# A change to a kernel

A Trainium2 kernel in raw Bass. Each change is traced through the code before it is run; then its result is given, and at the end why.

## The inputs

From the reference program:

~~~python
kernel_name = 'mk_seq_postln_d2_jaxref_r8_c44c4c'
~~~

The reference program's inputs, by name, type and shape:

~~~text
L0_attn_x: float32 [4, 512, 128]
L0_attn_Wq: float32 [128, 512]
L0_attn_Wkv: float32 [128, 1024]
L0_attn_Wout: float32 [512, 128]
L0_attn_lambda_q1: float32 [32]
L0_attn_lambda_k1: float32 [32]
L0_attn_lambda_q2: float32 [32]
L0_attn_lambda_k2: float32 [32]
L0_attn_gamma: float32 [64]
L0_ffn_input_patterns: float32 [1024, 128]
L0_ffn_process_input_weights: float32 [512, 1024]
L0_ffn_process_values: float32 [512, 64]
L0_ffn_output_input_weights: float32 [1024, 64]
L0_ffn_output_patterns: float32 [1024, 128]
L1_attn_W_in: float32 [128, 384]
L1_attn_b_in: float32 [384]
L1_attn_W_out: float32 [128, 128]
L1_attn_b_out: float32 [128]
L1_attn_gamma: float32 [128]
L1_attn_beta: float32 [128]
L1_ffn_router_w: float32 [8, 128]
L1_ffn_w_fc: float32 [8, 512, 128]
L1_ffn_w_proj: float32 [8, 128, 512]
L1_ffn_shared_fc: float32 [512, 128]
L1_ffn_shared_proj: float32 [128, 512]
~~~

## The kernel

This version passes the check below. Parts that the changes do not touch are left out, as marked.

~~~python
from contextlib import ExitStack
import math
import numpy as np
import concourse.bass as bass
from concourse import mybir
F32 = mybir.dt.float32
F16 = mybir.dt.float16
ALU = mybir.AluOpType
ACT = mybir.ActivationFunctionType
AX = mybir.AxisListType
P = 128
D = 128
# ... lines 13 to 23 left out
SROWS = 96
# ... lines 25 to 74 left out
def attention0(nc, M):
    A, PS = Plan0(), M.PS
# ... lines 77 to 83 left out
    with ctx:
# ... lines 85 to 108 left out
        def stack(a, g, i):
            return a[0:SROWS, 4 * (g % 4) + i, :]
# ... lines 111 to 116 left out
        def _(sp):
# ... lines 118 to 126 left out
            def load(g):
# ... lines 128 to 130 left out
                for dst, src in ((M.Qs, M.q0_dram), (M.Ks, M.k0_dram)):
                    sp.dma_start(dst[0:SROWS, 4 * (g % 4):4 * (g % 4) + 4, :], src[g]).then_inc(stack_in[g % 4], 16)
# ... lines 133 to 141 left out
        def _(pool):
            nc.gpsimd.memset(M.s1[:], 1.0).then_inc(s_set, 1)
        @block.tensor
        def _(pe):
# ... lines 146 to 174 left out
            def scores(n):
# ... lines 176 to 179 left out
                for half in range(2):
                    mm = pe.matmul(PS[:, bank + half, :], stack(M.Qs, g, 2 * j + half)[:, qt * P:(qt + 1) * P],
                                   stack(M.Ks, g, 2 * j + half), start=True, stop=True)
# ... lines 183 to 215 left out
        def _(act):
# ... lines 217 to 263 left out
        def _(dve):
# ... lines 265 to 359 left out
def attention1(nc, M):
    A, PS = Plan1(), M.PS
# ... lines 362 to 366 left out
    with ctx:
# ... lines 368 to 391 left out
        def _(sp):
# ... lines 393 to 429 left out
        def _(pool):
# ... lines 431 to 472 left out
        def _(pe):
# ... lines 474 to 561 left out
        def _(act):
# ... lines 563 to 604 left out
        def _(dve):
# ... lines 606 to 646 left out
def l0_output(nc, M):
    PS = M.PS
# ... lines 649 to 653 left out
    with ctx:
# ... lines 655 to 677 left out
        def _(sp):
# ... lines 679 to 685 left out
        def _(dve):
# ... lines 687 to 719 left out
        def _(act):
# ... lines 721 to 762 left out
        def _(pe):
# ... lines 764 to 829 left out
                for n in range(NTI):
                    i = b * NTI + n
                    if i >= 2:
                        pe.wait_ge(gelu, i - 1)
                    pe.matmul(PS[:, i % 2, :], M.patT[:, n * P:(n + 1) * P], M.xT[:, b * S:(b + 1) * S],
                              start=True, stop=True).then_inc(acts, 1)
def layernorm(nc, dve, link, M, first, n, var, std, count, out=None, done=None):
    def src(t):
        return M.x[:, first + t, :]
    out = src if out is None else out
    for t in range(n):
        ins = nc.vector.bn_stats(M.stats[:, t, :], src(t))
    link(ins)
    for t in range(n):
        ins = nc.vector.bn_aggr(M.mv[:, t, :], M.stats[:, t, :])
    ins.then_inc(var, 1)
    dve.wait_ge(std, count)
    link(nc.vector.reciprocal(M.rstd[:, 0:n], M.std[:, 0:n]))
    for t in range(n):
        ins = nc.vector.tensor_scalar(out(t), src(t), M.mv[:, t, 0:1], M.rstd[:, t:t + 1], ALU.subtract, ALU.mult)
    if done is None:
        link(ins)
    else:
        ins.then_inc(done, 1)
def ffn(nc, M):
    PS = M.PS
    NTI, NTP, NTO = N_IN // P, N_PROC // P, N_OUT // P
    NC = 2 * NX
    LV, CD = 8, 15
    ctx = ExitStack()
    def sem(name):
        return ctx.enter_context(nc.semaphore(f"ffn_{name}"))
    with ctx:
        own = sem("own")
        zeroed = sem("zeroed")
        compared = sem("compared")
        counted = sem("counted")
        equal = sem("equal")
        greater = sem("greater")
        ranked = sem("ranked")
        rep = sem("rep")
        part = sem("part")
        part_c = sem("part_c")
        lin = sem("lin")
        lin_g = sem("lin_g")
        pmax = sem("pmax")
        pexp = sem("pexp")
        prow = sem("prow")
        repT = sem("repT")
        repT_c = sem("repT_c")
        agg = sem("agg")
        agg_c = sem("agg_c")
        lin3 = sem("lin3")
        act3 = sem("act3")
        res = sem("res")
        res_c = sem("res_c")
        spreadb = sem("spread")
        var = sem("var")
        std = sem("std")
        std_z = sem("std_z")
        xn = sem("xn")
        xnT = sem("xnT")
        xnT_c = sem("xnT_c")
        w_in = [sem(f"w_in{i}") for i in range(M.NSTAGE)]
        w_hi = sem("w_hi")
        w_lo = sem("w_lo")
        l1_in = sem("l1_in")
        block = ctx.enter_context(nc.Block())
        @block.sync
        def _(sp):
            for c in range(NC):
                if c == M.NSTAGE:
                    M.load_l1(sp, l1_in)
                if c >= M.NSTAGE:
                    sp.wait_ge(w_lo, c - M.NSTAGE + 1)
                M.load_chunk(sp, c).then_inc(w_in[c % M.NSTAGE], 16)
            sp.wait_ge(l1_in, 16 * M.n_l1)
        @block.gpsimd
        def _(pool):
            nc.gpsimd.memset(M.colb[:], 0.0).then_inc(zeroed, 1)
# ... lines 910 to 915 stand in the diff
                    for n in range(NTI):
# ... lines 917 to 922 stand in the diff
                pe.matmul(out, M.tri16, M.eq16[:], start=True, stop=False, skip_group_check=True)
                for n in range(NTI - 1):
                    pe.matmul(out[:, n + 1:NTI], M.ones16, M.eq16[:, n:n + 1].broadcast_to([P, NTI - 1 - n, B]),
                              start=False, stop=False, skip_group_check=True)
                pe.wait_ge(greater, i)
                pe.matmul(out, M.ones16, M.gts[:].rearrange("p (o b) -> p o b", o=1).broadcast_to([P, NTI, B]),
                          start=False, stop=True, skip_group_check=True).then_inc(ranked, 1)
            count(0)
            rank(1)
            pe.wait_ge(rep, 1)
            for n in range(NTI):
                j = n % 4
                mm = pe.matmul(PS[32 * j:32 * j + 32, 0, :], M.colb[:, n, :], M.piwT[:, n, :], start=(n < 4), stop=(n >= 4),
                               skip_group_check=True)
# ... lines 937 to 942 stand in the diff
            mm.then_inc(repT, 1)
            pe.wait_ge(repT_c, 1)
            for n in range(NTP):
                mm = pe.matmul(PS[0:D_PV, 7, 0:B], M.pv[:, n, :], M.colp[:, n * B:(n + 1) * B],
                               start=(n == 0), stop=(n == NTP - 1))
            mm.then_inc(agg, 1)
            pe.wait_ge(agg_c, 1)
            for n in range(NTO):
                mm = pe.matmul(PS[:, 2, n * B:(n + 1) * B], M.oiwT[0:D_PV, n * P:(n + 1) * P], M.aggT[:], start=True, stop=True)
            mm.then_inc(lin3, 1)
            count(LV)
            rank(2)
            pe.wait_ge(rep, 2)
            for n in range(NTO):
                j = n % 4
                mm = pe.matmul(PS[32 * j:32 * j + 32, 3, 0:D], M.colb[:, n, :], M.opat[:, n, :], start=(n < 4), stop=(n >= 4),
                               skip_group_check=True)
            mm.then_inc(res, 1)
            pe.wait_ge(res_c, 1)
            for b in range(B):
                pe.matmul(PS[:, (7, 0, 1, 2)[b], 0:D], M.sel[:, b * P:(b + 1) * P], M.res[:], start=True, stop=True)\
                  .then_inc(spreadb, 1)
            for b in range(B):
                pe.wait_ge(xn, b + 1)
                if b >= 2:
                    pe.wait_ge(xnT_c, b - 1)
                for t in range(TPB):
                    mm = pe.transpose(PS[:, 4 + b % 2, t * P:(t + 1) * P], M.xn[b % 2][:, t, :], M.ident[:])
                mm.then_inc(xnT, 1)
        @block.scalar
        def _(act):
            def high(first, last):
                for c in range(first, last):
                    act.wait_ge(w_in[c % M.NSTAGE], 16 * (c // M.NSTAGE + 1))
                    nc.scalar.activation(M.wh[:, c, :], M.wst[:, c % M.NSTAGE, :], ACT.Copy, scale=WSCALE).then_inc(w_hi, 1)
            high(0, 8)
            act.wait_ge(part, 1)
            nc.scalar.activation(M.lins[:], PS[:, 0, :], ACT.Copy).then_inc(part_c, 1)
            act.wait_ge(lin, 1)
            nc.scalar.activation(M.rowa[:], PS[0:B, 1, :], ACT.Gelu).then_inc(lin_g, 1)
            high(8, 10)
            act.wait_ge(pmax, 1)
            nc.scalar.activation(M.rowb[:], M.rowa[:], ACT.Exp, bias=M.tops[:, 8:9]).then_inc(pexp, 1)
            nc.scalar.activation(M.idle[:, 0:1], M.eps[:, 0:1], ACT.Gelu)
            high(10, 14)
            act.wait_ge(repT, 1)
            nc.scalar.activation(M.colp[:], PS[:, 6, 0:NTP * B], ACT.Copy).then_inc(repT_c, 1)
            act.wait_ge(agg, 1)
            nc.scalar.activation(M.aggT[:], PS[0:D_PV, 7, 0:B], ACT.Copy).then_inc(agg_c, 1)
            act.wait_ge(lin3, 1)
            nc.scalar.activation(M.act3[:].rearrange("p n b -> p (n b)"), PS[:, 2, 0:NTO * B], ACT.Gelu).then_inc(act3, 1)
            high(14, NC)
            nc.scalar.activation(M.idle[:, 1:2], M.eps[:, 0:1], ACT.Sqrt)
            act.wait_ge(res, 1)
            nc.scalar.activation(M.res[:], PS[:, 3, 0:D], ACT.Copy).then_inc(res_c, 1)
            def root(b):
                act.wait_ge(var, b + 1)
                if b == 0:
                    act.wait_ge(zeroed, 2)
                tiles = slice(TPB * b, TPB * (b + 1))
                nc.scalar.activation(M.std[:, tiles], M.mv[:, tiles, 1], ACT.Sqrt, scale=1.0 + EPS_LN, bias=M.eps2[:, 0:1])\
                  .then_inc(std, 1)
            def take(b):
                act.wait_ge(xnT, b + 1)
                nc.scalar.activation(M.xT[:, b * S:(b + 1) * S], PS[:, 4 + b % 2, :], ACT.Identity,
                                     scale=M.gb1[:, 0:1], bias=M.gb1[:, 1:2]).then_inc(xnT_c, 1)
            root(0)
            root(1)
            for b in range(B):
                take(b)
                if b + 2 < B:
                    root(b + 2)
                if b + 3 == B:
                    nc.scalar.activation(M.stdz[:], M.mv[:, :, 1], ACT.Sqrt, bias=M.eps[:, 0:1]).then_inc(std_z, 1)
        @block.vector
        def _(dve):
            link = Links(dve, own)
            def low(c):
                if c < NC:
                    dve.wait_ge(w_hi, c + 1)
# ... lines 1023 to 1126 left out
def l1_output(nc, M):
    PS = M.PS
# ... lines 1129 to 1131 left out
    with ctx:
# ... lines 1133 to 1151 left out
        def _(pe):
# ... lines 1153 to 1195 left out
        def _(act):
# ... lines 1197 to 1217 left out
        def _(dve):
# ... lines 1219 to 1269 left out
def moe(nc, M):
    PS = M.PS
# ... lines 1272 to 1278 left out
    with ctx:
# ... lines 1280 to 1294 left out
        def _(pe):
# ... lines 1296 to 1330 left out
        def _(act):
# ... lines 1332 to 1350 left out
        def _(pool):
# ... lines 1352 to 1356 left out
        def _(dve):
# ... lines 1358 to 1414 left out
        def _(sp):
# ... lines 1416 to 1427 left out
def build(nc, I, out, debug=None):
    M = Memory()
    M.out_dram = out
    with ExitStack() as ctx:
# ... lines 1432 to 1435 left out
        M.PS = ctx.enter_context(nc.psum_tensor("PS", [P, 8, BANK], F32))
        M.q0_dram = dram("q0_scratch", [4 * B, SROWS, 4, S], F16)
        M.k0_dram = dram("k0_scratch", [4 * B, SROWS, 4, S], F16)
        M.q1_dram = dram("q1_scratch", [B, 4, 32, 4, S], F16)
        M.k1_dram = dram("k1_scratch", [B, 4, 32, 4, S], F16)
        M.x_dram, M.xT_dram = I["x"], I["xT"]
        M.gamma0_dram, M.Wout_dram, M.blk_dram, M.spread_dram = I["gamma0"], I["Wout"], I["blk"], I["spread"]
        M.x = sb("x_tokens", [P, NT, D])
        M.xT = sb("x_transposed", [P, T])
        M.ident = sb("ident", [P, P])
        M.eps = sb("eps", [P, 1])
        M.stats = sb("stats", [P, NT, 6])
        M.mv = sb("mv", [P, NT, 2])
        M.std = sb("std", [P, NT])
        M.rstd = sb("rstd", [P, NT])
        M.Qs = sb("q_stack", [P, NQK, S], F16)
        M.Ks = sb("k_stack", [P, NQK, S], F16)
        M.Pr = sb("exp_ring", [P, PRING, S])
        M.qk = sb("qk_parts", [P, 2, 4, 2, S], F16)
        M.V = sb("V", [P, 4, 512])
        M.Vn = sb("V_next", [P, 4, 512])
        M.negm = sb("neg_max", [P, 2, 16])
        M.mrow = [sb(f"max_row{i}", [16, P], F16) for i in range(2)]
        M.actsum = sb("actsum", [P, N_IN // P, B])
        M.ffn_in = ctx.enter_context(nc.semaphore("ffn_in"))
        M.piwT = M.qk[:].rearrange("p h a b c -> p (h a b c)").bitcast(F32).rearrange("p (n c) -> p n c", c=N_PROC)
        with ExitStack() as l0:
# ... lines 1463 to 1495 left out
            M.ones16, M.tri16 = (vv[:, 1920 + 64 * i:1984 + 64 * i].bitcast(F16) for i in range(2))
# ... lines 1497 to 1507 left out
        with ExitStack() as l1:
# ... lines 1509 to 1562 left out
            with ExitStack() as l1a:
# ... lines 1564 to 1566 left out
                with ExitStack() as at:
# ... lines 1568 to 1570 left out
                    M.Q1, M.K1 = ([a[:].rearrange("p a b -> p (a b)")[:, 2048 * n:2048 * (n + 1)].rearrange("p (w t) -> p w t", w=4)
                                   for n in range(2)] for a in (M.Qs, M.Ks))
# ... lines 1573 to 1683 left out
~~~

## The check

Each version is built for the chip and then run in the instruction-level simulator with its race detector on. The run must end, and the outputs must be finite and agree with the reference within bounds. A version can fail by a data race, a semaphore race, a deadlock, NaN or inf, wrong values, a read of memory that it has not written, or a refusal by the build. The simulator fills memory that was never written with NaN and refuses most reads of bytes that still belong to an earlier tile. The race detector takes semaphore waits and drains, with what follows from them, as order. Queue order serves between TensorE's matmuls and transposes, except in the row-tile case below; on another engine it does not order a compute instruction's write after an earlier compute instruction's read, whatever the distance. It also counts as data races, when nothing orders them, two engines on one PSUM bank and 32-partition quadrant, reads included; two matmuls from different row tiles of one tiling mode into one bank and quadrant; and two Pool instructions in which different Q7 cores both read or both write the same 16 partitions, the cores being counted from each operand's start partition. A wait on an engine's compute instruction covers its earlier compute instructions. Most reads of SBUF or PSUM bytes last written under another tensor's name are refused, padding included.

## Change 1, to the kernel above

~~~diff
--- before.py
+++ after.py
@@ -910,6 +910,9 @@
             nc.gpsimd.memset(M.eps2[:], EPS_LN * EPS_LN).then_inc(zeroed, 1)
         @block.tensor
         def _(pe):
+            def idle_work(n):
+                for _ in range(n):
+                    pe.matmul(PS[:, 6, :], M.ones16[0:SROWS], M.Ks[0:SROWS, 0, :], start=True, stop=True)
             def count(base):
                 for l in range(LV):
                     pe.wait_ge(compared, base + l + 1)
@@ -917,6 +920,7 @@
                         mm = pe.matmul(PS[:, 4, 0:B * CD], M.ones16, M.cmp[:, n].rearrange("p b c -> p (b c)"),
                                        start=(n == 0), stop=(n == NTI - 1))
                     mm.then_inc(counted, 1)
+                    idle_work(4)
             def rank(i):
                 pe.wait_ge(equal, i)
                 out = PS[:, 5, 0:NTI * B].rearrange("p (n b) -> p n b", b=B)
@@ -937,6 +941,7 @@
             mm.then_inc(part, 1)
             pe.wait_ge(part_c, 1)
             pe.matmul(PS[0:B, 1, :], M.sum4, M.lins[:], start=True, stop=True).then_inc(lin, 1)
+            idle_work(36)
             pe.wait_ge(prow, 1)
             for n in range(NTP):
                 mm = pe.transpose(PS[:, 6, n * B:(n + 1) * B], M.rowb[:, n * P:(n + 1) * P], M.ident[0:B, 0:B])
~~~

### Trace

1. The hunks, in order.
 - Hunk 1 defines `idle_work(n)`: n matmuls into `PS[:, 6, :]`, stationary `M.ones16[0:SROWS]`, moving `M.Ks[0:SROWS, 0, :]`, each `start=True, stop=True`, with no semaphore.
 - Hunk 2 calls `idle_work(4)` after each `counted` increment: 8 levels in each of `count(0)` and `count(LV)`, so 64 matmuls in all.
 - Hunk 3 calls `idle_work(36)` between the `lin` increment and `pe.wait_ge(prow, 1)`.
 - No allocation, tag or semaphore count changes.

2. Are the operands legal? `M.ones16` is `vv[:, 1920:1984].bitcast(F16)`: 64 fp32 columns become 128 fp16 columns. Rows 0:96 give a [96, 128] stationary operand. `M.Ks` is `[P, NQK, S]` F16, so the moving operand is [96, S]. `scores` already sends `stack(M.Ks, ...)`, which is `a[0:SROWS, 4 * (g % 4) + i, :]`, whole into `PS[:, bank + half, :]`, so S equals one bank row. Both operands are fp16, both start at partition 0, and the contraction is 96 on each side. The output is 128 partitions by one bank in fp32. The Trainium skill's PSUM page limits a matmul output to one bank, and this fills exactly one. Legal.

3. Who wrote the bytes read? For `Ks`, `load(g)` does `sp.dma_start(dst[0:SROWS, 4 * (g % 4):..., :], src[g])`. With g = 0, 4, 8, ... this fills slots 0 to 3, rows 0 to 95, under the name `k_stack`. Index 0 and rows 0:96 lie wholly inside that; rows 96 to 127, which this load does not write, are avoided by `SROWS`. `scores` consumes these stacks in attention0. For `ones16`, the first idle call follows `count` matmuls that read all 128 rows of `M.ones16` for level 0, so it was ready by then; `rank(1)` and `rank(2)` read it again later, so it must keep its contents through `idle_work(36)`.

4. Can something overwrite `Ks` slot 0 during ffn? The printed views on that tensor are `M.K1`, made under `l1a` for the next layer; slot 0 lies inside `K1`. Printed ffn DMAs are `M.load_chunk` into staging (`M.wst` is what ACT reads) and `M.load_l1`. The bodies of both, and the other aliases in lines 1463 to 1495 and 1509 to 1683, are left out. `piwT` shows that old attention buffers do get reused (`M.qk`), but no printed line puts anything in `Ks` here. This stays a residual doubt.

5. Bank 6 during `count(0)`: is there another user? Printed ffn users of banks: 4 for counts, 5 for ranks, 0 for `part`, 1 for `lin`, 6 for the `rowb` transposes, 7, 2, 3, then (7, 0, 1, 2) and 4 + b % 2. The only printed reader of bank 6 is ACT: `PS[:, 6, 0:NTP * B]` after `act.wait_ge(repT, 1)`. At level 0 nothing has been put there by ffn, and PE first waits `compared >= 1`. DVE lines 1023 to 1126 are left out; the printed bank map gives DVE nothing to fetch from bank 6.

6. `idle_work(36)` against the transposes: both write bank 6 from TensorE. The TensorE page states that matmuls start and complete in program order, so all 36 land before `mm = pe.transpose(PS[:, 6, n * B:(n + 1) * B], ...)`. Is the row tiling different? The transpose contracts B rows from partition 0, the idle matmul 96 rows from partition 0: they are not different row tiles of one tiling mode. The transposes replace columns 0:NTP*B, and ACT reads just those. Old sums remain only beyond them.

7. Does a later idle matmul hit bank 6 while ACT reads it? After the `repT` increment PE does `pe.wait_ge(repT_c, 1)`, and ACT attaches `repT_c` to the read itself. `count(LV)` comes after that and after `agg_c` and `lin3`, so the 32 second-round matmuls are ordered behind the read. No later printed ffn access uses bank 6.

8. Accumulation groups: `first_mm` clears only bank 6's bits. In `count`, the bank 4 group has closed with `stop=(n == NTI - 1)` before the idle calls. `rank`'s open group in bank 5 has no idle work inside it. No group is disturbed.

9. Semaphores and progress: `mm.then_inc(counted, 1)` still hangs on the real count matmul, since `idle_work` does not rebind the outer `mm`. After the loop, `count` does not use `mm` again; after `idle_work(36)`, `mm` is rebound by the transposes. The idle matmuls wait on nothing, so they only delay PE. Levels 0, 4 and 7 still wait for `compared` 1, 5 and 8.

10. Weighing: the riskiest access is the read of `M.Ks[0:SROWS, 0, :]` during ffn, supported by the printed `load` writes but exposed to unseen aliases. The bank 6 writes are closed by `pe.wait_ge(repT_c, 1)` and by TensorE order. The results are discarded before any printed read. The forecast is that the change passes.

Verdict before the run: it passes the check (chance of passing: 83 in 100).

### Result

The version passed the check.

## Why change 1 passed

A near version read memory that it had not written, or went out of bounds:

~~~text
RuntimeError: Attempt to read data for sbuf tensor k_stack (id: 15) accessed memory that's partially uninitialized
~~~

From that version to this one:

~~~diff
--- before.py
+++ after.py
@@ -913,5 +913,5 @@
             def idle_work(n):
                 for _ in range(n):
-                    pe.matmul(PS[:, 6, :], M.ones16, M.Ks[:, 0, :], start=True, stop=True)
+                    pe.matmul(PS[:, 6, :], M.ones16[0:SROWS], M.Ks[0:SROWS, 0, :], start=True, stop=True)
             def count(base):
                 for l in range(LV):
~~~

The easiest place to break was the moving operand of the added matmuls, `M.Ks[0:SROWS, 0, :]`. `M.Ks` has `P` = 128 partitions, but the printed writer, `sp.dma_start(dst[0:SROWS, 4 * (g % 4):4 * (g % 4) + 4, :], src[g])`, fills only rows 0 to 95, since `SROWS = 96`. The slice stops at the same row, and `M.ones16[0:SROWS]` gives the stationary operand the same 96 contraction rows.

The near version used `M.ones16` and `M.Ks[:, 0, :]`, so it also read rows 96 to 127. Its message names `k_stack` as "partially uninitialized", which fits 96 written rows of 128; the message does not name the rows, but the version that differs only by stopping at row 95 passed, so the unwritten bytes lie in rows 96 to 127. The deciding rule, that a plain matmul's read of unwritten memory fails, as the near version's did, comes from the check and the message.

The writes to bank 6 are safe too. The Trainium skill's TensorE page says matmuls complete in program order, so the idle results land before the transposes that overwrite the columns ScalarE reads. `pe.wait_ge(repT_c, 1)` keeps the second round of idle matmuls behind that read.

On a chip. No chip run of this version is shown, and a pass in the simulator leaves that open.

The trace in hindsight. The forecast was right. Step 3 decided it: it matched the written rows 0 to 95 to the slice and noted that rows 96 to 127 are avoided by `SROWS`. Steps 6 and 7 closed the bank 6 order by TensorE program order and `pe.wait_ge(repT_c, 1)`. The counts hold: two rounds of 8 levels with 4 matmuls give 64, 32 per round, plus 36. Step 4 rested on left-out aliases and the bodies of `load_chunk` and `load_l1`; step 5 left the vector engine's lines open. The pass settles both doubts for the simulator: no refused read and no reported conflict on bank 6.

To carry over. When filler matmuls reuse an existing buffer, compare the partitions they read with those its loads write, and cut both operands to that range; then check that the scratch PSUM bank's real reader is ordered before later filler writes.
